# A change to a kernel

A Trainium2 kernel in raw Bass. Each change is traced through the code before it is run; then its result is given, and at the end why.

## The inputs

From the reference program:

~~~python
kernel_name = 'mk_xattn_ffn_d2_seqx_r8_3f48c3'
~~~

The reference program's inputs, by name, type and shape:

~~~text
x: float32 [16, 64, 512]
ctx_4096: float32 [16, 64, 512]
L0_ffn_U1: float32 [512, 128]
L0_ffn_V1: float32 [128, 2752]
L0_ffn_U2: float32 [1376, 128]
L0_ffn_V2: float32 [128, 512]
L0_ffn_b1: float32 [2752]
L0_ffn_b2: float32 [512]
L1_xattn_Wq: float32 [1536, 512]
L1_xattn_Wk: float32 [384, 512]
L1_xattn_Wv: float32 [384, 512]
L1_xattn_Wo: float32 [512, 1536]
L1_ffn_gate_w: float32 [16, 512]
L1_ffn_bias: float32 [16]
L1_ffn_Wg: float32 [16, 256, 512]
L1_ffn_Wu: float32 [16, 256, 512]
L1_ffn_Wd: float32 [16, 512, 256]
L1_ffn_Sg: float32 [256, 512]
L1_ffn_Su: float32 [256, 512]
L1_ffn_Sd: float32 [512, 256]
~~~

## The kernel

This version passes the check below. Parts that the changes do not touch are left out, as marked.

~~~python
from contextlib import ExitStack
import concourse.bass as bass
from concourse import mybir
F32 = mybir.dt.float32
I32 = mybir.dt.int32
U32 = mybir.dt.uint32
ALU = mybir.AluOpType
ACT = mybir.ActivationFunctionType
AX_X = mybir.AxisListType.X
P = 128
QD = 32
B, S, D = 16, 64, 512
T = B * S
J = T // P
KC = D // P
DH = 8
RANK, INTER = 128, 1376
NF = -(-INTER // P)
LASTF = INTER - (NF - 1) * P
G, HG, HD = 4, 4, 96
NQT = G * 3
E, I, TOPK = 16, 256, 4
EW = (KC + I // P) * D
COLS = (48, 48, 48, 48, E, E)
COL0 = (0, 48, 96, 144, 192, 208)
TW = 224
TILES = T * TOPK // P + E - 1
RING = 4
EARLY = 4
EPS = 1e-5
SCALE = float(HD) ** -0.5
def build(nc, x_d, ctx_d, ctxT_d, cst_d, u1_d, v1_d, u2_d, v2_d, b1_d, b2_d,
          wq_d, wk_d, wv_d, wo_d, gw_d, gb_d, we_d, ws_d, free_d, out_d):
    slot_d = nc.dram_tensor("slot_rows", ((P + 1) * P, D), F32, kind="Internal").ap()
    quads_d = slot_d.rearrange("(c a j) (b e) -> c b j a e", a=4, j=QD, b=4)
    prob_d = nc.dram_tensor("probabilities", (2, P, D), F32, kind="Internal").ap()
    pquad_d = prob_d.rearrange("n (a j) (b e) -> n b j a e", a=4, b=4)
    id_d = nc.dram_tensor("slots", (P, 2 * P), F32, kind="Internal").ap()
    with ExitStack() as stack:
        def sb(name, shape, dt=F32):
            return stack.enter_context(nc.sbuf_tensor(name, shape, dt))
        def sem(name):
            return stack.enter_context(nc.semaphore(name))
        xr = sb("xr", [P, J, D])
# ... lines 45 to 47 left out
        r3 = sb("r3", [P, 6144])
        r4 = sb("r4", [P, 3072])
        rq = sb("rq", [P, 8192])
        kv = sb("kv", [P, 14336])
# ... lines 52 to 61 left out
        landed = cst[:, c0 + 153:c0 + 154]
# ... lines 63 to 69 left out
        v1 = r3[:, 512:512 + 2 * INTER]
        u2 = r3[:, 3264:3264 + NF * RANK].rearrange("p (c r) -> p c r", c=NF)
        v2 = r3[:, 4672:5184]
        b2 = r3[:, 5184:5696]
        b1 = r3[:, 5696:5696 + 2 * NF]
        wo = r3[:, 0:6144].rearrange("p (m d) -> p m d", m=NQT)
        ek = r4[:, 0:1024].rearrange("p (n d) -> p n d", n=2)
        eq = r4[:, 1024:2048].rearrange("p (n d) -> p n d", n=2)
        ekT = r4[:, 2048:3072].rearrange("p (n c) -> p n c", n=2)
        oT = r4[:, 0:3072].rearrange("p (n m t) -> p n m t", n=2, m=NQT)
        qT = rq[:, :].rearrange("p (n b h s) -> p n b h s", n=2, b=4, h=G * HG)
        hs = rq[:, 0:1024].rearrange("p (n t) -> p n t", n=2)
        ha = rq[:, 1024:2048].rearrange("p (n t) -> p n t", n=2)
# ... lines 83 to 86 left out
        wk = rq[:, 4096:4096 + KC * G * HD].rearrange("p (k m) -> p k m", k=KC)
        wv = rq[:, 5632:5632 + KC * G * HD].rearrange("p (k m) -> p k m", k=KC)
        kT = kv[:, 0:8192].rearrange("p (g b s) -> p g b s", g=G, b=B)
        v = kv[:, 8192:14336].rearrange("p (b c) -> p b c", b=B)
        ering = kv[:, 0:RING * EW]
# ... lines 92 to 94 left out
        xrow = rq[:, 0:1024].rearrange("p (n d) -> p n d", n=2)
        xT = rq[:, 1024:2048].rearrange("p (n c) -> p n c", n=2)
# ... lines 97 to 138 left out
        head = sb("head", [P, 8], I32)
# ... lines 140 to 145 left out
        ps = stack.enter_context(nc.psum_tensor("ps", [P, 8, 512], F32))
# ... lines 147 to 151 left out
        s_wk = sem("wk_loaded")
        s_wv = sem("wv_loaded")
        s_ct = [sem(f"ctxT_loaded{h}") for h in range(J // 2)]
        s_ffw = sem("ffn_weights_loaded")
        s_small = sem("gate_weights_loaded")
        s_wq = sem("wq_loaded")
        s_wo = sem("wo_loaded")
        s_ws = sem("shared_weights_loaded")
        s_ms = sem("memsets_done")
        s_idz = sem("slots_freed")
        s_pad = sem("free_rows_zeroed")
        chain_v = sem("vector_chain")
        chain_p = sem("pool_chain")
# ... lines 165 to 171 left out
        s_trc = sem("transposes_copied")
# ... lines 173 to 179 left out
        s_pr = sem("kv_projection_done")
        s_prc = sem("kv_projection_copied")
# ... lines 182 to 190 left out
        s_q = sem("q_done")
# ... lines 192 to 224 left out
        s_x4 = sem("x4_done")
        s_wdma = [sem(f"expert_weights_dma{i}") for i in range(2)]
        s_w = sem("expert_weights_ready")
        s_giw = sem("pool_waits_passed")
        s_gx = [sem(f"rows_loaded{i}") for i in range(2)]
        s_txc = sem("rows_transposed")
        s_eg = sem("expert_gate_up_done")
# ... lines 232 to 239 left out
        s_out = sem("output_started")
        ctx_units = []
# ... lines 242 to 244 left out
        lat_units = []
        for h in range(2):
            lat_units.append([("k", t, h, 1) for t in range(3)] + [("v", j, 1) for j in range(4 * h, 4 * h + 4)])
        prog = []
        fill = list(ctx_units)
        def unit():
            return ("kv", fill.pop(0))
# ... lines 252 to 288 left out
                    prog.append(("ln_t", *beside[i - 1]))
            prog += [("f_z", h, NF - 1), ("f_oz", h)]
            if h == 0:
                prog.append(("f_in", 1))
            for j in (range(1), range(4, 8))[h]:
                prog.append(("f_out", j))
        for i, u in enumerate(lat_units[0]):
            if i < 4:
                prog.append(("ln_stat", 2, 4 + i))
            prog.append(("kv", u))
            if i < 4:
                prog.append(("ln_z", 2, 4 + i))
            if 1 <= i < 5:
                prog.append(("ln_t", 2, 3 + i))
        for i, u in enumerate(lat_units[1]):
            prog.append(("kv", u))
            if i in (1, 3, 5, 6):
                prog.append(("q", 0, (1, 3, 5, 6).index(i)))
        NU = 2 * B
        tail_of = ((10, 1, "ln_z"), (11, 2, "ln_t"), (12, 1, "gate"), (13, 1, "place"))
        WAY = [((7, 0, "op0"), (9, 0, "op1"), (9, 1, "ln_stat")) + tail_of,
               ((7, 0, "op0"), (8, 0, "op1"), (9, 1, "ln_stat")) + tail_of,
               ((6, 0, "op0"), (7, 0, "op1"), (7, 1, "ln_stat"), (8, 1, "ln_z"), (9, 2, "ln_t"), (9, 1, "gate"),
                (10, 1, "place"))]
        def way(n, place):
            here = [(what, 3, j) if what[:3] == "ln_" else (what, j)
                    for j in range(J) for off, at, what in WAY[(j >= 4) + (j >= 5)] if at == place and n == 4 * j + off]
            prog.extend(sorted(here, key=lambda step: step[0] != "ln_z"))
        BESIDE = {25: (0,), 28: (1,), 29: (2,)}
        since = len(prog)
        for n in range(NU + 1):
            if n < NU:
                prog.append(("s", n))
            prog += [("gate_v", step[1]) for step in prog[since:] if step[0] == "gate"]
            since = len(prog)
            for j in BESIDE.get(n, ()):
                prog.append(("sh_gu", j))
            if n < NU:
                prog.append(("pn", n))
            q, r = n // 8, n % 8
            if q < 3 and r % 2 == 0:
                prog.append(("q", q + 1, r // 2))
# ... lines 331 to 344 left out
        def order(kinds):
            return {step: i for i, step in enumerate(p for p in prog if p[0] in kinds)}
        TRN = order(("a_t", "ln_t", "gate", "place", "count"))
        KVN = order(("kv",))
        LNN = order(("ln_z",))
        STN = order(("a_stat", "ln_stat"))
        block = stack.enter_context(nc.Block())
        def halves(unit):
            return slice(S * unit[-1], S * unit[-1] + S)
        def load_block(eng, block_of, par, landed):
            for b in range(4):
                eng.dma_start(xrow[b * QD:(b + 1) * QD, par, :].rearrange("p (a e) -> p a e", a=4),
                              quads_d[bass.ds(block_of, 1), b, :, :, :].rearrange("x j a e -> (x j) a e")).then_inc(landed, 16)
        def shared_down(j):
            return ps[:, (6 if j < J - 2 else 4) + j % 2, :]
        @block.sync
        def _(sp):
            sp.dma_start(crow[:, 0, :], ctx_d[0:P, :]).then_inc(s_c[0], 16)
            sp.dma_start(cst[:, 0:2 * P], cst_d[:, 0:2 * P]).then_inc(s_cst, 16)
            for j in range(J):
                if j:
                    sp.dma_start(crow[:, j, :], ctx_d[j * P:(j + 1) * P, :]).then_inc(s_c[j], 16)
                sp.dma_start(xr[:, j, :], x_d[j * P:(j + 1) * P, :]).then_inc(s_x[j], 16)
                if j in (2, 4):
                    h = j // 2 + 1
# ... lines 370 to 391 left out
            sp.wait_ge(s_ncm, J)
            sp.wait_ge(s_pr, len(ctx_units))
            sp.dma_start(wq, wq_d.rearrange("p (k m) -> p k m", k=KC)).then_inc(s_wq, 16)
            sp.wait_ge(s_fo, J)
            sp.wait_ge(s_xb, J)
            sp.wait_ge(s_act, 2 * NF)
            sp.dma_start(wo, wo_d.rearrange("p (m d) -> p m d", m=NQT)).then_inc(s_wo, 16)
            for n in range(NU):
                sp.wait_ge(s_pn, n + 1)
                sp.dma_start(prob_d[n % 2], prob[:, n % 2, :, :, :].rearrange("p b u i -> p (b u i)")).then_inc(s_pst[n % 2], 16)
                if n:
                    sp.wait_ge(s_ptv, n)
                sp.wait_ge(s_pst[n % 2], 16 * (n // 2 + 1))
                for b in range(4):
                    sp.dma_start(pquad[b * QD:(b + 1) * QD, :].rearrange("p (a e) -> p a e", a=4),
                                 pquad_d[n % 2, b, :, :, :]).then_inc(s_pld, 16)
                if n == 22:
                    sp.wait_ge(s_q, 4 * G)
                    sp.dma_start(wsh, ws_d).then_inc(s_ws, 16)
            sp.wait_ge(s_tabl, 1)
            sp.wait_ge(s_o, NU)
            loads = sp.value_load(head[0:1, 2:3], min_val=TOPK, max_val=E)
            first = sp.value_load(head[0:1, 0:1], min_val=0, max_val=E - 1)
            sp.dma_start(ering[:, 0:EW], we_d[bass.ds(first, 1), :, :].rearrange("a p n -> (a p) n")).then_inc(s_wdma[0], 16)
            sp.wait_ge(s_tab, 1)
            for k in range(TOPK):
                sp.wait_ge(s_zs[k], 16 * J)
            for i in range(2):
                block_of = sp.value_load(tab[0:1, i:i + 1], min_val=0, max_val=P)
                load_block(sp, block_of, i, s_gx[i])
            sp.wait_ge(s_wdma[0], 16)
            sp.sem_inc(s_w, 1)
            second = sp.value_load(head[0:1, 1:2], min_val=0, max_val=E - 1)
            sp.dma_start(ering[:, EW:2 * EW], we_d[bass.ds(second, 1), :, :].rearrange("a p n -> (a p) n")).then_inc(s_wdma[1], 16)
            sp.wait_ge(s_wdma[1], 16)
            sp.sem_inc(s_w, 1)
            for j in range(J - 3, J):
                sp.wait_ge(s_x4, j + 1)
                sp.dma_start(out_d[j * P:(j + 1) * P, :], xr[:, j, :]).then_inc(s_out, 16)
            sp.wait_ge(s_tab, 1)
            with sp.Fori(2, loads) as o:
                expert = sp.value_load(tab[0:1, bass.ds(o + COL0[4], 1)], min_val=0, max_val=E - 1)
                free = sp.value_load(tab[0:1, bass.ds(o + COL0[5], 1)], min_val=0, max_val=TILES)
                at = sp.value_load(ringi[0:1, bass.ds(o, 1)], min_val=0, max_val=(RING - 1) * EW)
                sp.wait_ge(s_ed, free + 1)
                sp.dma_start(ering[:, bass.ds(at, EW)],
                             we_d[bass.ds(expert, 1), :, :].rearrange("a p n -> (a p) n")).then_inc(s_wdma[1], 16)
                sp.wait_ge(s_wdma[1], 16 * o)
                sp.sem_inc(s_w, 1)
        @block.gpsimd
        def _(pool):
            def link(ins, n=[0]):
                n[0] += 1
                ins.then_inc(chain_p, 1)
                pool.wait_ge(chain_p, n[0])
# ... lines 447 to 452 left out
            def root(col):
                stats[0] += 1
                pool.wait_ge(s_stat, stats[0])
                link(pool.tensor_scalar(ve[:, col:col + 1], mv[:, col, 1:2], EPS, None, ALU.add))
                pool.tensor_tensor(rstd[:, col:col + 1], ve[:, col:col + 1], half[:, :], ALU.pow).then_inc(s_rstd, 1)
            def place_ids(j):
                for k in range(TOPK):
                    if j:
                        pool.wait_ge(s_sc[k], 16 * j)
                    pool.indirect_dma_start(
                        out=id_d.rearrange("a (b c) -> (a b) c", c=2),
                        out_offset=bass.IndirectOffsetOnAxis(ap=sloti[:, j, k:k + 1], axis=0),
                        in_=tokw[:, j, k, :], in_offset=None).then_inc(s_sc[k], 16)
# ... lines 466 to 521 left out
            def rows_before(i):
                return pool.value_load(tab[0:1, bass.ds(i + COL0[3], 1)], min_val=16, max_val=8 * TILES + 16)
# ... lines 524 to 529 left out
            for i in range(4):
                add_rows(tail + i, i % 2, rows_before(tail + i))
            pool.wait_ge(s_ys[0], 8 * tail + 32)
            pool.wait_ge(s_ys[1], 8 * tail + 32)
        @block.scalar
        def _(act):
            for h in range(2):
                act.dma_start(ctxT[:, :, h * 256:(h + 1) * 256], ctxT_d[:, :, h * 256:(h + 1) * 256]).then_inc(s_ct[h], 16)
                if h == 0:
                    act.dma_start(wv, wv_d.rearrange("p (k m) -> p k m", k=KC)).then_inc(s_wv, 16)
            act.dma_start(wk, wk_d.rearrange("p (k m) -> p k m", k=KC)).then_inc(s_wk, 16)
            act.wait_ge(s_ms, 2)
            act.activation(ssum[:, 0, :], zero[:, 0:4], ACT.Exp)
            def copied(step, dst):
                n = TRN[step]
                act.wait_ge(s_tr, n + 1)
                act.copy(dst, ps[:, n % 2, :] if len(dst.shape) == 2 else
                         ps[:, n % 2, :].rearrange("p (k t) -> p k t", k=KC)).then_inc(s_trc, 1)
            def out_rows(j):
                act.wait_ge(s_x4, j + 1)
                act.dma_start(out_d[j * P:(j + 1) * P, :], xr[:, j, :]).then_inc(s_out, 16)
            for step in prog:
                kind = step[0]
                if kind == "a_prep":
                    j = step[1]
                    act.wait_ge(s_c[j], 16)
                    act.wait_ge(s_ncm, j + 1)
                    if j >= 2:
                        act.wait_ge(s_tr, TRN[("a_t", j - 2)] + 1)
                    act.activation(ek[:, j % 2, :], crow[:, j, :], ACT.Exp, bias=ncm[:, j:j + 1],
                                   accum_out=ksum[:, j:j + 1]).then_inc(s_ek, 1)
# ... lines 561 to 572 left out
                    copied(step, ekT[:, j % 2, :])
                elif kind == "ln_t":
                    copied(step, zT[:, :, step[2] * P:(step[2] + 1) * P])
                elif kind == "kv":
                    unit = step[1]
                    n = KVN[step]
                    bank = ps[:, 6 + n % 2, :]
                    act.wait_ge(s_pr, n + 1)
                    if unit[0] == "k":
                        _, t, h, _ = unit
                        bs = slice(8 * h, 8 * h + 8)
                        act.copy(kT[0:HD, t, bs, halves(unit)],
                                 bank[0:HD, :].rearrange("p (b s) -> p b s", b=8))
                        act.copy(kT[32 * t:32 * t + 32, 3, bs, halves(unit)],
                                 bank[HD:P, :].rearrange("p (b s) -> p b s", b=8)).then_inc(s_prc, 1)
                    else:
                        j = unit[1]
                        act.copy(v[halves(unit), 2 * j, :], bank[0:S, 0:G * HD])
                        act.copy(v[halves(unit), 2 * j + 1, :], bank[S:P, 0:G * HD]).then_inc(s_prc, 1)
                elif kind == "f_in":
                    h = step[1]
# ... lines 594 to 628 left out
                elif kind == "gate":
# ... lines 630 to 632 left out
                    if j:
                        act.wait_ge(s_mk, j)
                    act.activation(gsc[:, 0, :], ps[:, n % 2, 0:E], ACT.Exp, scale=-1.0).then_inc(s_trc, 1)
                elif kind in ("place", "count"):
                    n = TRN[step]
                    act.wait_ge(s_tr, n + 1)
                    if kind == "count":
                        act.copy(nE, ps[:, n % 2, 0:E]).then_inc(s_trc, 1)
                    else:
                        if step[1]:
                            act.wait_ge(s_sl, step[1])
                        act.copy(pos[:, :], ps[:, n % 2, 0:E]).then_inc(s_trc, 1)
                elif kind == "sh_gu":
                    j = step[1]
# ... lines 647 to 659 left out
                    j = step[1]
                    act.wait_ge(s_ht, j + 1)
                    act.copy(zgT[:, j % 2, :], ps[:, 2 + j % 2, 0:I]).then_inc(s_htc, 1)
                elif kind == "tables":
                    act.wait_ge(s_tabt, 1)
                    act.copy(tab[:, :], ps[0:1, 1, 0:TW]).then_inc(s_tab, 1)
                elif kind == "sh_d" and step[1] >= 3:
                    out_rows(step[1] - 3)
            def z_copy(i, par):
                act.wait_ge(s_tz, i + 1)
                act.copy(zgT[:, par, :], ps[:, 2 + par, 0:I]).then_inc(s_tzc, 1)
            def silu(i, par):
                act.wait_ge(s_eg, i + 1)
                act.activation(sg[:, par, :], ps[:, 4 + par, 0:I], ACT.Silu).then_inc(s_esil, 1)
            def x_load(i, par):
                block_of = act.value_load(tab[0:1, bass.ds(i, 1)], min_val=0, max_val=P)
                act.wait_ge(s_txc, i - 1)
                load_block(act, block_of, par, s_gx[par])
            act.wait_ge(s_tabl, 1)
            act.wait_ge(s_tab, 1)
            tail = act.value_load(head[0:1, 4:5], min_val=28, max_val=TILES - 3)
            def act_step(i, par, more=True):
                z_copy(i - 1, 1 - par)
                if more:
                    x_load(i + 3, 1 - par)
                silu(i, par)
# ... lines 686 to 708 left out
        def _(dve):
            count = [0]
            def link(ins):
                count[0] += 1
                ins.then_inc(chain_v, 1)
                dve.wait_ge(chain_v, count[0])
            def probs(n):
                dve.wait_ge(s_p, n + 1)
                link(dve.reciprocal(srs[:, n % 4, :], ssum[:, n % 4, :]))
                dve.tensor_tensor(prob[:, n % 2, :, :, :], prob[:, n % 2, :, :, :],
                                  srs[:, n % 4, :].rearrange("p (b u i) -> p b u i", b=1, i=1).to_broadcast((P, 4, 4, QD)),
                                  ALU.mult).then_inc(s_pn, 1)
            def pick(row, j, to):
                link(dve.tensor_tensor(ohs[:, :, :], onehot[:, j, :, :],
                                       row.rearrange("p (a e) -> p a e", a=1).to_broadcast((P, TOPK, E)), ALU.mult))
                link(dve.tensor_reduce(to, ohs[:, :, :], AX_X, ALU.add))
# ... lines 725 to 728 left out
            def chosen(to, row, op, key, values):
                link(dve.scalar_tensor_tensor(hit, row, key, values, op, ALU.mult))
                return dve.tensor_reduce(to, hit, AX_X, ALU.add)
            def route_loads():
# ... lines 733 to 749 left out
                link(dve.tensor_scalar(tf[:, 4:5], tf[:, 5:6], 2.0, -4.0, ALU.mult, ALU.add))
                dve.tensor_copy(head[:, 0:5], tf[:, 0:5]).then_inc(s_tabl, 1)
            def route_columns():
                behind = tf[:, 6:7]
# ... lines 754 to 763 left out
                link(chosen(cols[:, 2:3], iota16, ALU.is_equal, order, ringo))
                link(chosen(cols[:, 3:4], startT, ALU.is_equal, part, used))
                link(dve.tensor_tensor(cols[:, 3:4], cols[:, 3:4], behind, ALU.max))
                link(dve.tensor_scalar(cols[:, 3:4], cols[:, 3:4], 16.0, landed, ALU.mult, ALU.add))
                link(chosen(cols[:, 4:5], ordx, ALU.is_equal, part, ue))
                chosen(cols[:, 5:6], ordx, ALU.is_equal, part4, eu).then_inc(s_tabc, 1)
            def stat(col, src):
                link(dve.bn_stats(st[:, col % 2, :], src))
                dve.bn_aggr(mv[:, col, :], st[:, col % 2, :]).then_inc(s_stat, 1)
            for step in prog:
                kind = step[0]
                if kind == "a_stat":
                    j = step[1]
# ... lines 777 to 916 left out
                elif kind == "place":
                    j = step[1]
                    dve.wait_ge(s_trc, TRN[step] + 1)
                    dve.wait_ge(s_mk, j + 1)
                    link(dve.tensor_tensor(slot[:, :], pos[:, :], iota16c, ALU.add))
# ... lines 922 to 930 left out
                    j = step[1]
                    dve.wait_ge(s_hsil, j + 1)
                    dve.tensor_tensor(zs[:, j, :], ps[:, 4 + j % 2, I:2 * I], sg[:, j % 2, :],
                                      ALU.mult).then_inc(s_hz, 1)
                elif kind == "sh_d":
                    j = step[1]
                    dve.wait_ge(s_hd, j + 1)
                    dve.wait_ge(s_x3, j + 1)
                    dve.tensor_tensor(xr[:, j, :], shared_down(j), xr[:, j, :], ALU.add).then_inc(s_x4, 1)
            def turn(i, par):
                dve.wait_ge(s_gx[par], i * 32 + (64 if par == 0 else 32))
                if not isinstance(i, int) or i >= 2:
                    dve.wait_ge(s_eg, i - 1)
                dve.transpose(xT[:, par, :].rearrange("p (k a j) -> p a k j", k=KC, a=4),
                              xrow[:, par, :].rearrange("p (a k i) -> p a k i", a=4, k=KC)).then_inc(s_txc, 1)
            def mul(i, par):
                dve.wait_ge(s_esil, i + 1)
                dve.tensor_tensor(zg[:, par, :], ps[:, 4 + par, I:2 * I], sg[:, par, :], ALU.mult).then_inc(s_ez, 1)
            def column(i):
                return dve.value_load(tab[0:1, bass.ds(i, 1)], min_val=0, max_val=P)
            def y_copy(i, par):
                col = column(i)
                dve.wait_ge(s_ed, i + 2)
                if not isinstance(i, int) or i >= 2:
                    dve.wait_ge(s_ys[par], i * 8 if par == 0 else i * 8 - 8)
                dve.tensor_scalar(yrow[:, par, :], ps[:, 6 + par, :], wts[:, bass.ds(col, 1)], None,
                                  ALU.mult).then_inc(s_yc, 1)
            dve.wait_ge(s_tabl, 1)
            tail = dve.value_load(head[0:1, 4:5], min_val=28, max_val=TILES - 3)
            turn(0, 0)
            turn(1, 1)
            for i in range(3):
                mul(i, i % 2)
                if i < 2:
                    turn(i + 2, i % 2)
            dve.wait_ge(s_ids, 1)
            y_copy(0, 0)
            turn(4, 0)
            y_copy(1, 1)
            mul(3, 1)
            with dve.Fori(4, tail + 2, 2) as n:
                for i, par in ((n, 0), (n + 1, 1)):
                    turn(i + 1, 1 - par)
                    y_copy(i - 2, par)
                    mul(i, par)
            turn(tail + 3, 1)
            for i in range(2):
                y_copy(tail + i, i)
                mul(tail + 2 + i, i)
            for i in range(2):
                y_copy(tail + 2 + i, i)
        @block.tensor
        def _(pe):
            pe.wait_ge(s_cst, 16)
            def tbank(step):
                n = TRN[step]
                if n >= 2:
                    pe.wait_ge(s_trc, n - 1)
                return ps[:, n % 2, :]
            def transposes(bank, src, n):
                for c in range(n):
                    mm = pe.transpose(bank[:, c * P:(c + 1) * P], src[:, c * P:(c + 1) * P], ident)
                return mm
            def normed(layer, j):
                pe.wait_ge(s_trc, TRN[("ln_t", layer, j)] + 1)
            def dense(out, lhs, rhs, n):
                for k in range(n):
                    mm = pe.matmul(out, lhs(k), rhs(k), start=(k == 0), stop=(k == n - 1))
                return mm
            for step in prog:
# ... lines 1001 to 1005 left out
                elif kind == "a_kvs":
                    j = step[1]
                    pe.wait_ge(s_trc, TRN[("a_t", j)] + 1)
                    pe.wait_ge(s_ct[j // 2], 16)
                    if j >= 2:
                        pe.wait_ge(s_kvm, j - 1)
                    dense(ps[:, 2 + j % 2, 0:P], lambda k: ekT[:, j % 2, k * P:(k + 1) * P],
                          lambda k: ctxT[:, k, j * P:(j + 1) * P], KC).then_inc(s_kvs, 1)
                elif kind == "a_out":
                    j = step[1]
# ... lines 1016 to 1020 left out
                    pe.matmul(ps[:, 5, :], blk8, eq[:, j % 2, :], start=True, stop=True).then_inc(s_a, 1)
                elif kind == "kv":
                    unit = step[1]
                    n = KVN[step]
                    lat = unit[-1]
                    src = zT if lat else ctxT
                    js = range(4 * unit[2], 4 * unit[2] + 4) if unit[0] == "k" else (unit[1],)
                    if n >= 2:
                        pe.wait_ge(s_prc, n - 1)
                    if n == len(ctx_units):
                        pe.wait_ge(s_x2, J)
                    if lat:
                        for j in js:
                            normed(2, j)
                    else:
                        for j in js[::2]:
                            pe.wait_ge(s_ct[j // 2], 16)
                    if unit[0] == "k":
                        pe.wait_ge(s_wk, 16)
                        t, h = unit[1:3]
                        dense(ps[:, 6 + n % 2, :], lambda k: wk[:, k, t * P:(t + 1) * P],
                              lambda k: src[:, k, h * 512:(h + 1) * 512], KC).then_inc(s_pr, 1)
                    else:
                        pe.wait_ge(s_wv, 16)
                        j = unit[1]
                        dense(ps[:, 6 + n % 2, 0:G * HD], lambda k: src[:, k, j * P:(j + 1) * P],
                              lambda k: wv[:, k, :], KC).then_inc(s_pr, 1)
                elif kind == "ln_t":
                    n = LNN[("ln_z", *step[1:])]
                    pe.wait_ge(s_z, n + 1)
                    transposes(tbank(step), zrow[:, n % 2, :], KC).then_inc(s_tr, 1)
                elif kind == "f_in":
                    h = step[1]
                    for j in range(4 * h, 4 * h + 4):
                        normed(1, j)
                    if h == 0:
                        pe.wait_ge(s_ffw, 6 * 16)
                        pe.wait_ge(s_prc, len(ctx_units))
                    else:
                        pe.wait_ge(s_ptc, 1)
# ... lines 1061 to 1108 left out
                                   lambda k: zT[:, k, 256 * q:256 * q + 256], KC)
                    mm.then_inc(s_q, 1)
                elif kind == "s":
                    n = step[1]
                    b, hf = divmod(n, 2)
                    q = b // 4
                    if n == 0:
                        pe.wait_ge(s_prc, len(ctx_units) + 14)
                    pe.wait_ge(s_qca, 4 * q + 2 * hf + 2)
                    pe.wait_ge(s_qcv, 4 * q + 2 * hf + 2)
                    if n >= 2:
                        pe.wait_ge(s_p, n - 1)
                    for u in range(4):
                        g = 2 * hf + u // 2
# ... lines 1123 to 1137 left out
                    mm.then_inc(s_o, 1)
                elif kind in ("op0", "op1"):
                    j = step[1]
                    pe.wait_ge(s_oc, 4 * j + (3 if kind == "op0" else 4))
                    if kind == "op0":
                        if j == 0:
                            pe.wait_ge(s_wo, 16)
                        else:
                            pe.wait_ge(s_x3, j)
                    for m in range(NQT // 2 * int(kind[2]), NQT // 2 * (int(kind[2]) + 1)):
                        mm = pe.matmul(ps[:, 7, :], oT[:, j % 2, m, :], wo[:, m, :], start=(m == 0), stop=(m == NQT - 1))
                    if kind == "op1":
                        mm.then_inc(s_op, 1)
                elif kind == "gate":
                    j = step[1]
                    normed(3, j)
# ... lines 1154 to 1156 left out
                elif kind == "place":
# ... lines 1158 to 1163 left out
                    pe.matmul(bank[:, 0:E], tri, mask[:, j, :], start=True, stop=False)
                    pe.matmul(bank[:, 0:E], ones, mcum[:, j, :], start=False, stop=True).then_inc(s_tr, 1)
                elif kind == "count":
                    pe.wait_ge(s_mk, J)
                    pe.matmul(tbank(step)[:, 0:E], ones, mcum[:, J, :], start=True, stop=True).then_inc(s_tr, 1)
                elif kind == "sh_gu":
# ... lines 1170 to 1179 left out
                    dense(ps[:, 4 + j % 2, :], lambda k: zT[:, k, j * P:(j + 1) * P],
                          lambda k: wsh[:, k * D:(k + 1) * D], KC).then_inc(s_hg, 1)
                elif kind == "sh_t":
                    j = step[1]
# ... lines 1184 to 1189 left out
                elif kind == "tables":
                    pe.wait_ge(s_tabc, 1)
                    pe.wait_ge(s_trc, len(TRN))
                    for c in range(6):
                        mm = pe.matmul(ps[0:1, 1, COL0[c]:COL0[c] + COLS[c]], cols[:, c:c + 1], ident[:, 0:COLS[c]],
                                       start=True, stop=True)
                    mm.then_inc(s_tabt, 1)
                elif kind == "sh_d" and step[1] < J - 1:
                    j = step[1]
                    pe.wait_ge(s_htc, j + 1)
                    if j == 0:
                        pe.wait_ge(s_oc, NU)
                        pe.wait_ge(s_x3, J)
                    if 2 <= j < J - 2:
                        pe.wait_ge(s_x4, j - 1)
                    dense(shared_down(j), lambda c: zgT[:, j % 2, c * P:(c + 1) * P],
                          lambda c: wsh[:, (KC + c) * D:(KC + c + 1) * D], I // P).then_inc(s_hd, 1)
            def last_down():
                j = J - 1
                pe.wait_ge(s_htc, j + 1)
                dense(shared_down(j), lambda c: zgT[:, j % 2, c * P:(c + 1) * P],
                      lambda c: wsh[:, (KC + c) * D:(KC + c + 1) * D], I // P).then_inc(s_hd, 1)
            def up(sem, value):
                if not isinstance(value, int) or value > 0:
                    pe.wait_ge(sem, value)
            def slot_of(i):
                return pe.value_load(tab[0:1, bass.ds(i + 96, 1)], min_val=0, max_val=(RING - 1) * EW)
            def load_of(i):
                return pe.value_load(tab[0:1, bass.ds(i + 48, 1)], min_val=1, max_val=E)
            def gate_up(i, par, load, at):
                pe.wait_ge(s_w, load)
                pe.wait_ge(s_txc, i + 1)
                up(s_ez, i - 1)
                dense(ps[:, 4 + par, :], lambda k: xT[:, par, k * P:(k + 1) * P],
                      lambda k: ering[:, bass.ds(at + k * D, D)], KC).then_inc(s_eg, 1)
            def act_in(i, par, copied):
                pe.wait_ge(s_ez, i + 1)
                up(s_tzc, copied)
                transposes(ps[:, 2 + par, :], zg[:, par, :], I // P).then_inc(s_tz, 1)
            def down(i, par, copied, at):
                pe.wait_ge(s_tzc, i + 1)
                up(s_yc, copied)
                dense(ps[:, 6 + par, :], lambda c: zgT[:, par, c * P:(c + 1) * P],
                      lambda c: ering[:, bass.ds(at + (KC + c) * D, D)], I // P).then_inc(s_ed, 1)
            pe.wait_ge(s_tabl, 1)
            pe.wait_ge(s_tab, 1)
            first = load_of(0), slot_of(0)
            last_down()
            def pe_step(i, par, copied=None):
                old = slot_of(i - 2)
                load, at = load_of(i), slot_of(i)
                down(i - 2, par, i - 3 if copied is None else copied, old)
                act_in(i - 1, 1 - par, i - 2)
                gate_up(i, par, load, at)
            pe.wait_ge(s_trc, len(TRN))
            pe.wait_ge(s_x4, J)
            pe.sem_inc(s_ed, 1)
            gate_up(0, 0, *first)
            load, at = load_of(1), slot_of(1)
            gate_up(1, 1, load, at)
            act_in(0, 0, 0)
            load, at = load_of(2), slot_of(2)
            old = slot_of(0)
            gate_up(2, 0, load, at)
            act_in(1, 1, 0)
            down(0, 0, 0, old)
            pe.wait_ge(s_idl, 16)
            for c in range(2):
                mm = pe.transpose(ps[:, 0, c * P:(c + 1) * P], idrow[:, :, c], ident)
            mm.then_inc(s_idt, 1)
            pe_step(3, 1)
            tail = pe.value_load(head[0:1, 4:5], min_val=28, max_val=TILES - 3)
# ... lines 1262 to 1274 left out
_INS = ["x", "ctx", "ctxT", "consts", "U1", "V1", "U2", "V2", "b1", "b2", "Wq", "Wk", "Wv", "Wo",
        "gate", "bias", "experts", "shared", "free_slots"]
def kernel(**inputs):
# ... lines 1278 to 1283 left out
    def chunks(w):
        n = w.shape[0] // P
        return np.ascontiguousarray(w.reshape(n, P, -1).transpose(1, 0, 2).reshape(P, -1))
# ... lines 1287 to 1316 left out
    def expert(g, u, d, quads=False):
        gu = np.concatenate([g.T, u.T], axis=1)
        if quads:
            gu = gu.reshape(4, KC, QD, 2 * I).transpose(1, 0, 2, 3)
        gu = gu.reshape(KC, P, 2 * I)
        return np.concatenate([gu.transpose(1, 0, 2).reshape(P, -1), chunks(d.T)], axis=1)
# ... lines 1323 to 1337 left out
    for name in _INS:
        arr = np.ascontiguousarray(host[name])
        arrays[f"in_{name}"] = arr
        args.append(nc.dram_tensor(f"in_{name}", arr.shape, _mybir.dt.from_np(arr.dtype), kind="ExternalInput").ap())
    out = nc.dram_tensor("out", (T + P, D), F32, kind="ExternalOutput").ap()
# ... lines 1343 to 1346 left out
~~~

## The check

Each version is built for the chip and then run in the instruction-level simulator with its race detector on. The run must end, and the outputs must be finite and agree with the reference within bounds. A version can fail by a data race, a semaphore race, a deadlock, NaN or inf, wrong values, a read of memory that it has not written, or a refusal by the build. The simulator fills memory that was never written with NaN and refuses most reads of bytes that still belong to an earlier tile. The race detector takes semaphore waits and drains, with what follows from them, as order. Queue order serves between TensorE's matmuls and transposes, except in the row-tile case below; on another engine it does not order a compute instruction's write after an earlier compute instruction's read, whatever the distance. It also counts as data races, when nothing orders them, two engines on one PSUM bank and 32-partition quadrant, reads included; two matmuls from different row tiles of one tiling mode into one bank and quadrant; and two Pool instructions in which different Q7 cores both read or both write the same 16 partitions, the cores being counted from each operand's start partition. A wait on an engine's compute instruction covers its earlier compute instructions. Most reads of SBUF or PSUM bytes last written under another tensor's name are refused, padding included.

## Change 1, to the kernel above

~~~diff
--- before.py
+++ after.py
@@ -26,6 +26,7 @@
 TW = 224
 TILES = T * TOPK // P + E - 1
 RING = 4
+PIECES = EW // D
 EARLY = 4
 EPS = 1e-5
 SCALE = float(HD) ** -0.5
@@ -292,6 +293,7 @@
                 prog.append(("f_in", 1))
             for j in (range(1), range(4, 8))[h]:
                 prog.append(("f_out", j))
+        prog.append(("q", 0, 0))
         for i, u in enumerate(lat_units[0]):
             if i < 4:
                 prog.append(("ln_stat", 2, 4 + i))
@@ -300,10 +302,8 @@
                 prog.append(("ln_z", 2, 4 + i))
             if 1 <= i < 5:
                 prog.append(("ln_t", 2, 3 + i))
-        for i, u in enumerate(lat_units[1]):
-            prog.append(("kv", u))
-            if i in (1, 3, 5, 6):
-                prog.append(("q", 0, (1, 3, 5, 6).index(i)))
+            if i in (2, 4, 6):
+                prog.append(("q", 0, i // 2))
         NU = 2 * B
         tail_of = ((10, 1, "ln_z"), (11, 2, "ln_t"), (12, 1, "gate"), (13, 1, "place"))
         WAY = [((7, 0, "op0"), (9, 0, "op1"), (9, 1, "ln_stat")) + tail_of,
@@ -313,7 +313,7 @@
         def way(n, place):
             here = [(what, 3, j) if what[:3] == "ln_" else (what, j)
                     for j in range(J) for off, at, what in WAY[(j >= 4) + (j >= 5)] if at == place and n == 4 * j + off]
-            prog.extend(sorted(here, key=lambda step: step[0] != "ln_z"))
+            prog.extend(sorted(here, key=lambda step: ("ln_z", "ln_stat").index(step[0]) if step[0] in ("ln_z", "ln_stat") else 2))
         BESIDE = {25: (0,), 28: (1,), 29: (2,)}
         since = len(prog)
         for n in range(NU + 1):
@@ -321,6 +321,8 @@
                 prog.append(("s", n))
             prog += [("gate_v", step[1]) for step in prog[since:] if step[0] == "gate"]
             since = len(prog)
+            if n < len(lat_units[1]):
+                prog.append(("kv", lat_units[1][n]))
             for j in BESIDE.get(n, ()):
                 prog.append(("sh_gu", j))
             if n < NU:
@@ -351,12 +353,19 @@
         block = stack.enter_context(nc.Block())
         def halves(unit):
             return slice(S * unit[-1], S * unit[-1] + S)
+        def load_expert(sp, expert, at, landed):
+            for c in range(PIECES):
+                sp.dma_start(ering[:, bass.ds(at + c * D, D)],
+                             we_d[bass.ds(expert, 1), :, c * D:(c + 1) * D].rearrange("a p n -> (a p) n")).then_inc(landed, 16)
         def load_block(eng, block_of, par, landed):
             for b in range(4):
                 eng.dma_start(xrow[b * QD:(b + 1) * QD, par, :].rearrange("p (a e) -> p a e", a=4),
                               quads_d[bass.ds(block_of, 1), b, :, :, :].rearrange("x j a e -> (x j) a e")).then_inc(landed, 16)
+        EARLY_KV = len(ctx_units) + len(lat_units[0])
+        def kv_bank(n):
+            return ps[:, 6 + n % 2 if n < EARLY_KV else 7, :]
         def shared_down(j):
-            return ps[:, (6 if j < J - 2 else 4) + j % 2, :]
+            return ps[:, (6 if j < J - 2 else 0) + j % 2, :]
         @block.sync
         def _(sp):
             sp.dma_start(crow[:, 0, :], ctx_d[0:P, :]).then_inc(s_c[0], 16)
@@ -410,22 +419,21 @@
                     sp.dma_start(wsh, ws_d).then_inc(s_ws, 16)
             sp.wait_ge(s_tabl, 1)
             sp.wait_ge(s_o, NU)
+            first = sp.value_load(head[0:1, 0:1], min_val=0, max_val=E - 1)
+            load_expert(sp, first, 0, s_wdma[0])
             loads = sp.value_load(head[0:1, 2:3], min_val=TOPK, max_val=E)
-            first = sp.value_load(head[0:1, 0:1], min_val=0, max_val=E - 1)
-            sp.dma_start(ering[:, 0:EW], we_d[bass.ds(first, 1), :, :].rearrange("a p n -> (a p) n")).then_inc(s_wdma[0], 16)
+            second = sp.value_load(head[0:1, 1:2], min_val=0, max_val=E - 1)
             sp.wait_ge(s_tab, 1)
             for k in range(TOPK):
                 sp.wait_ge(s_zs[k], 16 * J)
             for i in range(2):
                 block_of = sp.value_load(tab[0:1, i:i + 1], min_val=0, max_val=P)
                 load_block(sp, block_of, i, s_gx[i])
-            sp.wait_ge(s_wdma[0], 16)
-            sp.sem_inc(s_w, 1)
-            second = sp.value_load(head[0:1, 1:2], min_val=0, max_val=E - 1)
-            sp.dma_start(ering[:, EW:2 * EW], we_d[bass.ds(second, 1), :, :].rearrange("a p n -> (a p) n")).then_inc(s_wdma[1], 16)
-            sp.wait_ge(s_wdma[1], 16)
-            sp.sem_inc(s_w, 1)
-            for j in range(J - 3, J):
+            load_expert(sp, second, EW, s_wdma[1])
+            for i in range(2):
+                sp.wait_ge(s_wdma[i], 16 * PIECES)
+                sp.sem_inc(s_w, 1)
+            for j in range(J):
                 sp.wait_ge(s_x4, j + 1)
                 sp.dma_start(out_d[j * P:(j + 1) * P, :], xr[:, j, :]).then_inc(s_out, 16)
             sp.wait_ge(s_tab, 1)
@@ -434,9 +442,8 @@
                 free = sp.value_load(tab[0:1, bass.ds(o + COL0[5], 1)], min_val=0, max_val=TILES)
                 at = sp.value_load(ringi[0:1, bass.ds(o, 1)], min_val=0, max_val=(RING - 1) * EW)
                 sp.wait_ge(s_ed, free + 1)
-                sp.dma_start(ering[:, bass.ds(at, EW)],
-                             we_d[bass.ds(expert, 1), :, :].rearrange("a p n -> (a p) n")).then_inc(s_wdma[1], 16)
-                sp.wait_ge(s_wdma[1], 16 * o)
+                load_expert(sp, expert, at, s_wdma[1])
+                sp.wait_ge(s_wdma[1], 16 * PIECES * o)
                 sp.sem_inc(s_w, 1)
         @block.gpsimd
         def _(pool):
@@ -545,9 +552,6 @@
                 act.wait_ge(s_tr, n + 1)
                 act.copy(dst, ps[:, n % 2, :] if len(dst.shape) == 2 else
                          ps[:, n % 2, :].rearrange("p (k t) -> p k t", k=KC)).then_inc(s_trc, 1)
-            def out_rows(j):
-                act.wait_ge(s_x4, j + 1)
-                act.dma_start(out_d[j * P:(j + 1) * P, :], xr[:, j, :]).then_inc(s_out, 16)
             for step in prog:
                 kind = step[0]
                 if kind == "a_prep":
@@ -576,7 +580,7 @@
                 elif kind == "kv":
                     unit = step[1]
                     n = KVN[step]
-                    bank = ps[:, 6 + n % 2, :]
+                    bank = kv_bank(n)
                     act.wait_ge(s_pr, n + 1)
                     if unit[0] == "k":
                         _, t, h, _ = unit
@@ -663,8 +667,6 @@
                 elif kind == "tables":
                     act.wait_ge(s_tabt, 1)
                     act.copy(tab[:, :], ps[0:1, 1, 0:TW]).then_inc(s_tab, 1)
-                elif kind == "sh_d" and step[1] >= 3:
-                    out_rows(step[1] - 3)
             def z_copy(i, par):
                 act.wait_ge(s_tz, i + 1)
                 act.copy(zgT[:, par, :], ps[:, 2 + par, 0:I]).then_inc(s_tzc, 1)
@@ -767,6 +769,12 @@
                 link(dve.tensor_scalar(cols[:, 3:4], cols[:, 3:4], 16.0, landed, ALU.mult, ALU.add))
                 link(chosen(cols[:, 4:5], ordx, ALU.is_equal, part, ue))
                 chosen(cols[:, 5:6], ordx, ALU.is_equal, part4, eu).then_inc(s_tabc, 1)
+            def turn(i, par):
+                dve.wait_ge(s_gx[par], i * 32 + (64 if par == 0 else 32))
+                if not isinstance(i, int) or i >= 2:
+                    dve.wait_ge(s_eg, i - 1)
+                dve.transpose(xT[:, par, :].rearrange("p (k a j) -> p a k j", k=KC, a=4),
+                              xrow[:, par, :].rearrange("p (a k i) -> p a k i", a=4, k=KC)).then_inc(s_txc, 1)
             def stat(col, src):
                 link(dve.bn_stats(st[:, col % 2, :], src))
                 dve.bn_aggr(mv[:, col, :], st[:, col % 2, :]).then_inc(s_stat, 1)
@@ -934,15 +942,11 @@
                                       ALU.mult).then_inc(s_hz, 1)
                 elif kind == "sh_d":
                     j = step[1]
+                    if j >= J - 2:
+                        turn(j - (J - 2), j % 2)
                     dve.wait_ge(s_hd, j + 1)
                     dve.wait_ge(s_x3, j + 1)
                     dve.tensor_tensor(xr[:, j, :], shared_down(j), xr[:, j, :], ALU.add).then_inc(s_x4, 1)
-            def turn(i, par):
-                dve.wait_ge(s_gx[par], i * 32 + (64 if par == 0 else 32))
-                if not isinstance(i, int) or i >= 2:
-                    dve.wait_ge(s_eg, i - 1)
-                dve.transpose(xT[:, par, :].rearrange("p (k a j) -> p a k j", k=KC, a=4),
-                              xrow[:, par, :].rearrange("p (a k i) -> p a k i", a=4, k=KC)).then_inc(s_txc, 1)
             def mul(i, par):
                 dve.wait_ge(s_esil, i + 1)
                 dve.tensor_tensor(zg[:, par, :], ps[:, 4 + par, I:2 * I], sg[:, par, :], ALU.mult).then_inc(s_ez, 1)
@@ -957,8 +961,6 @@
                                   ALU.mult).then_inc(s_yc, 1)
             dve.wait_ge(s_tabl, 1)
             tail = dve.value_load(head[0:1, 4:5], min_val=28, max_val=TILES - 3)
-            turn(0, 0)
-            turn(1, 1)
             for i in range(3):
                 mul(i, i % 2)
                 if i < 2:
@@ -966,17 +968,18 @@
             dve.wait_ge(s_ids, 1)
             y_copy(0, 0)
             turn(4, 0)
+            mul(3, 1)
             y_copy(1, 1)
-            mul(3, 1)
             with dve.Fori(4, tail + 2, 2) as n:
                 for i, par in ((n, 0), (n + 1, 1)):
                     turn(i + 1, 1 - par)
+                    mul(i, par)
                     y_copy(i - 2, par)
-                    mul(i, par)
             turn(tail + 3, 1)
-            for i in range(2):
-                y_copy(tail + i, i)
-                mul(tail + 2 + i, i)
+            mul(tail + 2, 0)
+            y_copy(tail, 0)
+            y_copy(tail + 1, 1)
+            mul(tail + 3, 1)
             for i in range(2):
                 y_copy(tail + 2 + i, i)
         @block.tensor
@@ -1026,7 +1029,7 @@
                     src = zT if lat else ctxT
                     js = range(4 * unit[2], 4 * unit[2] + 4) if unit[0] == "k" else (unit[1],)
                     if n >= 2:
-                        pe.wait_ge(s_prc, n - 1)
+                        pe.wait_ge(s_prc, n - 1 if n < EARLY_KV else n)
                     if n == len(ctx_units):
                         pe.wait_ge(s_x2, J)
                     if lat:
@@ -1038,12 +1041,12 @@
                     if unit[0] == "k":
                         pe.wait_ge(s_wk, 16)
                         t, h = unit[1:3]
-                        dense(ps[:, 6 + n % 2, :], lambda k: wk[:, k, t * P:(t + 1) * P],
+                        dense(kv_bank(n), lambda k: wk[:, k, t * P:(t + 1) * P],
                               lambda k: src[:, k, h * 512:(h + 1) * 512], KC).then_inc(s_pr, 1)
                     else:
                         pe.wait_ge(s_wv, 16)
                         j = unit[1]
-                        dense(ps[:, 6 + n % 2, 0:G * HD], lambda k: src[:, k, j * P:(j + 1) * P],
+                        dense(kv_bank(n)[:, 0:G * HD], lambda k: src[:, k, j * P:(j + 1) * P],
                               lambda k: wv[:, k, :], KC).then_inc(s_pr, 1)
                 elif kind == "ln_t":
                     n = LNN[("ln_z", *step[1:])]
@@ -1112,8 +1115,8 @@
                     n = step[1]
                     b, hf = divmod(n, 2)
                     q = b // 4
-                    if n == 0:
-                        pe.wait_ge(s_prc, len(ctx_units) + 14)
+                    if n in (0, B):
+                        pe.wait_ge(s_prc, EARLY_KV if n == 0 else len(KVN))
                     pe.wait_ge(s_qca, 4 * q + 2 * hf + 2)
                     pe.wait_ge(s_qcv, 4 * q + 2 * hf + 2)
                     if n >= 2:
@@ -1142,6 +1145,7 @@
                     if kind == "op0":
                         if j == 0:
                             pe.wait_ge(s_wo, 16)
+                            pe.wait_ge(s_prc, len(KVN))
                         else:
                             pe.wait_ge(s_x3, j)
                     for m in range(NQT // 2 * int(kind[2]), NQT // 2 * (int(kind[2]) + 1)):
@@ -1202,6 +1206,8 @@
                         pe.wait_ge(s_x3, J)
                     if 2 <= j < J - 2:
                         pe.wait_ge(s_x4, j - 1)
+                    if j == J - 2:
+                        pe.wait_ge(s_trc, len(TRN))
                     dense(shared_down(j), lambda c: zgT[:, j % 2, c * P:(c + 1) * P],
                           lambda c: wsh[:, (KC + c) * D:(KC + c + 1) * D], I // P).then_inc(s_hd, 1)
             def last_down():
@@ -1241,8 +1247,6 @@
                 down(i - 2, par, i - 3 if copied is None else copied, old)
                 act_in(i - 1, 1 - par, i - 2)
                 gate_up(i, par, load, at)
-            pe.wait_ge(s_trc, len(TRN))
-            pe.wait_ge(s_x4, J)
             pe.sem_inc(s_ed, 1)
             gate_up(0, 0, *first)
             load, at = load_of(1), slot_of(1)
@@ -1252,6 +1256,7 @@
             old = slot_of(0)
             gate_up(2, 0, load, at)
             act_in(1, 1, 0)
+            pe.wait_ge(s_x4, J)
             down(0, 0, 0, old)
             pe.wait_ge(s_idl, 16)
             for c in range(2):
~~~

### Trace

1. Hunks in order.
- PIECES = EW // D = 3072 // 512 = 6.
- ("q",0,0) moves ahead of lat_units[0]. ("q",0,1..3) go after i = 2, 4, 6 of that loop.
- The loop over lat_units[1] is removed, and its seven units enter the "s" loop at n = 0..6.
- `way` sorts ln_stat second.
- load_expert: six DMAs per expert into ering, on s_wdma.
- kv_bank: the late units use bank 7 only.
- shared_down for j = 6, 7 moves from banks 4, 5 to banks 0, 1.
- sync: expert loads are reordered, and all output rows are stored from sync.
- scalar: out_rows is removed.
- vector: `turn` moves up, turns 0 and 1 go into sh_d 6 and 7, and mul/y_copy are reordered.
- tensor: the s_prc waits change, and s_trc and s_x4 waits move.

2. load_expert. Six pieces of 512 columns cover 3072 = EW. Each adds 16, so 96 per expert. The waits `16 * PIECES` and `16 * PIECES * o` agree: at o = 2, s_wdma[1] holds 96 from the second expert plus 96 from the loop, which is 192 = 16*6*2. Every threshold is the total issued so far on that semaphore, so no partial count can meet it. The source keeps the partition dimension of 128 rows. This closes.

3. shared_down on banks 0 and 1. For j = 6, PE waits `s_trc, len(TRN)`, so every copy out of banks 0 and 1 by the transposes is finished. Bank 1 also holds the tables matmuls. j = 7 runs in last_down, after `pe.wait_ge(s_tab, 1)`, which follows the ACT copy of the table. Bank 0 is used again by the idrow transposes, which come after `pe.wait_ge(s_x4, J)`. This closes.

4. gate_up(0) on bank 4 without the former s_x4 wait. It waits s_txc >= 1. That increment comes from turn(0) at DVE's sh_d 6, and last_down before it waits s_htc 8. The chain s_htc 8, s_ht 8 depends on the shared gate products being read out of banks 4 and 5; the sh_t wait itself is left out. down(0) on bank 6 waits `s_x4, J`. No failure shows here.

5. Vector turns moved into sh_d 6 and 7. turn(0) waits s_gx[0] >= 64, from four DMAs of 16. Sync issues those after s_o, s_tab and s_zs. s_tab depends on the "tables" step, and whether that precedes sh_d 6 in `prog` is left out (331 to 344). s_tab does not need s_x4 in any printed line. mul before y_copy: mul(3) waits s_esil 4, which needs gate_up(3), inside pe_step(3) after down(1). down(1) has copied = 0, so it waits for no y_copy. In the loop at i = 4, down(2) needs s_yc 1, given by y_copy(0) already issued. At i = 5, down(3) needs s_yc 2, from y_copy(1). This does not lock.

6. Late kv units and bank 7. Late unit n waits `s_prc >= n`, so the previous copy out of the single bank is done. op0 at j = 0 waits `s_prc, len(KVN)`. "s" at n = 16 waits the same count, and lat_units[1] supplies k for batches 8..15 and v for j = 4..7 (batches 8..15), first needed at n = 16. The results themselves are in time.

7. Operands of the late kv units: are wk and wv still intact at n = 0..6? The layout is:
- `qT = rq[:, :].rearrange("p (n b h s) -> ...", n=2, b=4, h=G * HG)`: half 0 is columns 0..4095, half 1 is 4096..8191.
- `wk = rq[:, 4096:4096 + KC * G * HD]`: 4*4*96 = 1536, so 4096..5631.
- `wv = rq[:, 5632:...]`: 5632..7167.

So half 1 of qT lies on wk and wv. Each q holds four batches (`zT[:, k, 256 * q:256 * q + 256]`), with two halves for four values of q. The copies of q are in omitted lines, but half 0 must serve q 0: before the change ("q",0,0) came at i = 1, with further k and v units still to read wk and wv. The next q must be kept beside q 0, which scores n = 0..7 still read, so it takes half 1.

8. The step order by hand for the new loop:
- n = 0: s 0, kv ("k",0,1,1), pn 0, then `q < 3 and r % 2 == 0` gives ("q",1,0).
- n = 1: s 1, kv ("k",1,1,1), pn 1.
- n = 2: s 2, kv ("k",2,1,1), pn 2, ("q",1,1).
- n = 3..6: kv v units for j = 4..7, with ("q",1,2) at n = 4 and ("q",1,3) at n = 6.

Thus copies of ("q",1,0) write half 1 of rq while six more units are still to read wk or wv there. If group 0 is heads 0..3, batch 0 covers 4096..4351, which is wk k = 0, output columns 0..255; unit ("k",1,1,1) reads columns 128..255 of exactly that chunk. Whatever heads a group holds, batch 2 of half 1 is 6144..7167, wholly in wv, which the v units read.

9. Is the pair ordered? The write waits for s_q of its own matmuls, which on PE precede kv at n = 1. The kv reader waits `s_prc, n`, the ACT copy of the previous unit, which in ACT's order comes before the ("q",1,0) copies. It also waits s_wk, already 16. s 1 waits s_qca and s_qcv >= 4, which are the four steps of q 0. No printed wait puts the n = 1 read after the q 1 copy, or that copy after the read. An omitted wait in the copy for all kv work on ACT would stop ACT before its own later kv copies; and an order with the copy first would leave corrupted weights. In the old order all kv matmuls preceded ("q",1,0) on PE, so s_q covered the reads; that cover is gone.

10. The early q 0 writes half 0. The wq wait and zT columns 0..255 come from ln_t j = 0, 1, ahead of it. Its order against hs and ha readers rests partly on omitted lines, but f_out matmuls precede it on PE.

11. Ranking. The overwrite of wk/wv by q 1 copies is met at score steps 0 to 2, long before the expert phase. Values would also come out wrong, but the detector should see the unordered PE read and copy write of rq first. The forecast is a data race, with wrong values as the next likeliest report.

Verdict before the run: it fails with a data race (chance of passing: 5 in 100).

### Result

The version failed with a data race.

~~~text
RaceCondition: Single-core race (core 0)
WRITE(rq) without proper synchronization with prior op READ(rq) which is PE instruction #383, but this WRITE is only synchronized with PE instructions through #378.
Prior Instruction I-4880 :  PE Matmult wait:S[wk_loaded]>=16 out=[dt.float32@ps_set+3584:[[4096, 128], [1, 512]]] in=[dt.float32@zT_set+512:[[4096, 128], [1, 512]], dt.float32@rq_set+4224:[[8192, 128], [1, 128]]] start_tensor_calc=True stop_tensor_calc=False tile_size=(128, 128) tile_position=(0, 0) 
Current Instruction I-2815 : DVE TensorCopy wait:S[q_done]>=5 out=[dt.float32@rq_set+4288:[[8192, 32], [1024, 4], [1, 64]]] in=[dt.float32@ps_set+395264:[[4096, 32], [1, 256]]] 
~~~

## Trying a fix

Steps 7 to 9 found it. The Vector write at rq+4288, released by q_done>=5, is the ("q",1,0) copy; Matmult #383, reading rq+4224, is ("k",1,1,1); the cover ends at #378. All late kv matmuls must precede ("q",1,0) on PE, so q 1 moves.

~~~diff
--- before.py
+++ after.py
@@ -329,6 +329,7 @@
                 prog.append(("pn", n))
             q, r = n // 8, n % 8
-            if q < 3 and r % 2 == 0:
-                prog.append(("q", q + 1, r // 2))
+            if q < 3 and (r % 2 == 0 if q else r >= 6):
+                for g in ((r // 2,) if q else (2 * r - 12, 2 * r - 11)):
+                    prog.append(("q", q + 1, g))
             way(n, 0)
             if 1 <= n <= NU:
~~~

The seven kv units stay at n = 0..6. Groups 0 and 1 of q 1 follow the last unit at n = 6, groups 2 and 3 come at n = 7, so s_q >= 5 covers every read of wk and wv, and s 8 still finds its queries. Two q steps in a row lean on left-out bank waits. The untested expert phase, with its early turns and bank changes, may hide a second fault. Chance of passing: 77 in 100.

The patched version passed the check.

The run confirms that the moved q 1 steps remove the race. It did not test a hunk alone, and the patched version was not run on a chip. The patch cures the fault but gives up q 1's spread over n = 0 to 6. "must precede" is too strong: copies held for `s_pr` would be ordered too, though on ACT they would also have to move behind its late kv copies, as step 9 notes, and the Vector copies and PE's next q steps would have to move behind the late kv matmuls too. Two late units a step, with q 1 at n = 4 to 7, is another order, untried.

## Why change 1 failed

The rule is the message's: a write needs synchronisation, such as a wait, that covers the earlier read. In the first kernel all seven projections of `lat_units[1]` preceded `("q", 1, 0)` on PE, so `s_q` covered them.

A chip would be harmed: the Trainium skill ("Trainium Architecture — The Big Picture") calls unsynchronised concurrent access to the same memory a real hazard, and the copy overwrites weights that later units still need.

The trace in hindsight. Steps 7 to 9 decided it, and they hold: the overlap of `qT` half 1 with `wk` and `wv`, and the lost cover of `s_q`.

Step 7 inferred that q 1 takes half 1, its copies being left out, and the message settles that. Steps 4, 5 and 10 rested partly on left-out lines. Step 11's wrong values were not shown by a run, since the detector stopped first. The patched version leaves the load_expert pieces, the moved turns, the early `("q", 0, 0)` and the bank 0 and 1 change as they were, and it passed with them, so those doubts are settled for the simulator.

To carry over. When work is moved later to overlap other phases, list each buffer it reads that aliases another view, and check that every later writer of that view is still ordered, directly or through other waits, after the last of the moved reads; a wait on that read or, if a compute instruction makes it, on a later compute instruction of its engine does this.
